# A change to a kernel

A Trainium2 kernel in raw Bass. Each change is traced through the code before it is run; then its result is given, and at the end why.

## The inputs

From the reference program:

~~~python
kernel_name = 'mk_gps_d1_gnn_r8_20bd48'
~~~

The reference program's inputs, by name, type and shape:

~~~text
x: float32 [1250, 768]
src: int32 [41250]
dst: int32 [41250]
edge_type_34: int32 [41250]
L0_gnn_W_rel: float32 [34, 768, 768]
L0_gnn_W_root: float32 [768, 768]
L0_gnn_b_rgcn: float32 [768]
L0_gnn_W_gcn: float32 [768, 768]
L0_gnn_b_gcn: float32 [768]
L0_mix_w_qkv: float32 [768, 768]
L0_mix_temp: float32 [12, 1]
L0_mix_w_out: float32 [768, 768]
L0_mix_b_out: float32 [768]
L0_ffn_g1: float32 [768]
L0_ffn_b1: float32 [768]
L0_ffn_g2: float32 [768]
L0_ffn_b2: float32 [768]
L0_ffn_Wr: float32 [768]
L0_ffn_br: float32 []
L0_ffn_Wq: float32 [768, 768]
L0_ffn_bq: float32 [768]
L0_ffn_Wk: float32 [768, 768]
L0_ffn_bk: float32 [768]
L0_ffn_Wv: float32 [768, 768]
L0_ffn_bv: float32 [768]
L0_ffn_Wo: float32 [768, 768]
L0_ffn_bo: float32 [768]
L0_ffn_Wm: float32 [768, 768]
L0_ffn_bm: float32 [768]
L0_ffn_W1: float32 [768, 384]
L0_ffn_bf1: float32 [384]
L0_ffn_W2: float32 [384, 768]
L0_ffn_bf2: float32 [768]
~~~

## The kernel

This version passes the check below. Parts that the changes do not touch are left out, as marked.

~~~python
from contextlib import ExitStack
import math
import concourse.bass as bass
from concourse import mybir
ALU = mybir.AluOpType
ACT = mybir.ActivationFunctionType
AX = mybir.AxisListType
F32 = mybir.dt.float32
F32R = mybir.dt.float32r
F16 = mybir.dt.float16
I32 = mybir.dt.int32
U32 = mybir.dt.uint32
U16 = mybir.dt.uint16
N, D = 1250, 768
NT, T = 125, 10
KC = D // 128
HALF = D // 2
E = 41250
EC = E // NT
R = 34
NREL = R + 2
EB = 128
G = 2
SBE = EB * G
NSB = 2 * math.ceil((E // SBE + T) / 2)
NSB = 4 * math.ceil(NSB / 4)
NB = NSB * G
PAIRS, PT = NREL // 2, 2 * T
COUNT_PAIRS = math.ceil(NSB / PT)
NSBP = COUNT_PAIRS * PT + 1
NBP = NSBP * G
COUNT_FROM = PAIRS - 1 - COUNT_PAIRS
assert NSBP >= NSB + 2
H, DH = 12, 64
TOP = int(round(0.15 * N))
TH = TOP // 2
FF = 384
FK = FF // 128
EPS = 1e-5
MAGIC = 12582912.0
COLS = [(0, 416), (416, 416), (832, 418)]
SCRATCH = {
    "y": (NREL * N, D),
    "table": (EB * NBP, 4),
    "x1": (N, D),
    "hidden": (N, D),
    "mix": (N, D),
    "hf": (N, D),
    "score": (N,),
    "rank": (N,),
}
class Chain:
    def __init__(self, eng, sem):
        self.eng, self.sem, self.n, self.i, self.per = eng, sem, 0, None, 0
    def __call__(self, ins):
        self.n += 1
        ins.then_inc(self.sem, 1)
        self.wait()
    def wait(self):
        self.eng.wait_ge(self.sem, self.n if self.i is None else self.i * self.per + self.n)
    def enter(self, i, per):
        self.i, self.per, self.start = i, per, self.n
    def leave(self, times):
        assert self.n - self.start == self.per, (self.n - self.start, self.per)
        self.n = self.start + self.per * times
        self.i = None
def build(nc, a, out, scr):
    stack = ExitStack()
    with stack, nc.allow_non_contiguous_dma(reason="bias columns and 1250 scores, a few KB"):
        _build(nc, a, out, scr, stack)
def _build(nc, a, out, scr, top):
    def allocate(ctx, **where):
        def sb(name, shape, dt=F32):
            return ctx.enter_context(nc.sbuf_tensor(name, shape, dt, **where))
        return sb
    live = []
    def sem(name):
        live.append(nc.alloc_semaphore(name=name))
        return live[-1]
    def recycle():
        nc.clear_and_free_semaphores(live)
        live.clear()
        nc.all_engine_barrier()
    def sems(name, n):
        return [sem(f"{name}{i}") for i in range(n)]
    psum = top.enter_context(nc.psum_tensor("psum", [128, 8, 512], F32))
    def wide(slot, rows=NT, w=HALF):
        return psum[0:rows, 2 * slot:2 * slot + 2, 0:w]
# ... lines 89 to 95 left out
    identh = sb0("identh", [128, 128], F16)
    ones = sb0("ones", [128, 128])
    iota16 = sb0("iota16", [128, N], F16)
    dinv = sb0("dinv", [NT, T])
    prefix = sb0("prefix", [NT, NT])
    def stats(dve, link, src, tmp, mv, t):
        for h in range(2):
            ins = nc.vector.bn_stats(tmp[:, t, h * 6:h * 6 + 6], src[:, t, h * HALF:(h + 1) * HALF])
            link(ins)
# ... lines 105 to 109 left out
    def rows_mm(slot, ah, al, wh, wl, cols, kc=KC):
        last = None
        for k in range(kc):
            for h in range(2):
                last = split_mm(psum[0:cols.stop - cols.start, 2 * slot + h, 0:HALF], ah[:, k, cols], al[:, k, cols],
                                wh[:, k, h * HALF:(h + 1) * HALF], wl[:, k, h * HALF:(h + 1) * HALF],
                                k == 0, k == kc - 1)
        return last
    def polish(link, r, v, tmp):
        link(nc.vector.tensor_tensor(tmp, r, r, ALU.mult))
        link(nc.vector.tensor_tensor(tmp, tmp, v, ALU.mult))
        link(nc.vector.tensor_scalar(tmp, tmp, -0.5, 1.5, ALU.mult, ALU.add))
        link(nc.vector.tensor_tensor(r, r, tmp, ALU.mult))
    def norm_block(tag, src_dram, xs, then, sink=None):
        with ExitStack() as ctx:
# ... lines 125 to 128 left out
            ld, st, sq, ch, co = (sem(tag + n) for n in ("loaded", "stats", "sqrt", "chain", "const"))
            block = ctx.enter_context(nc.Block())
            @block.sync
            def _(sp):
                if src_dram is not None:
                    sp.dma_start(xs[:, :, :], tiled(src_dram)).then_inc(ld, 16)
            @block.gpsimd
            def _(pool):
                if tag == "ln_x":
                    nc.gpsimd.memset(ident[:, :], 0.0).then_inc(co, 1)
                    nc.gpsimd.memset(identh[:, :], 0.0).then_inc(co, 1)
                    nc.gpsimd.memset(ones[:, :], 1.0).then_inc(co, 1)
                    pool.iota(iota16[:, :], pattern=[[1, N]], base=0, channel_multiplier=0,
                              allow_small_or_imprecise_dtypes=True).then_inc(co, 1)
                    pool.wait_ge(co, 4)
                    for m in (ident, identh):
# ... lines 145 to 153 left out
            def _(dve):
                link = Chain(dve, ch)
                if src_dram is not None:
                    dve.wait_ge(ld, 16)
# ... lines 158 to 165 left out
    def transpose_block(tag, xs, ah, al):
        with ExitStack() as ctx:
            tr, hi, lo = (sem(tag + n) for n in ("transposed", "high", "low"))
# ... lines 169 to 183 left out
            def _(act):
                for t in range(T):
                    act.wait_ge(tr, t + 1)
                    for h in range(2):
                        nc.scalar.activation(part(ah, t)[:, h], src(t)[:, h], ACT.Copy).then_inc(hi, 1)
            @block.vector
            def _(dve):
                for t in range(T):
                    dve.wait_ge(hi, 2 * t + 2)
                    for h in range(2):
                        nc.vector.tensor_tensor(part(al, t)[:, h], src(t)[:, h], part(ah, t)[:, h].bitcast(F32),
                                                ALU.subtract).then_inc(lo, 1)
    def rows_block(tag, ah, al, weights, sink, kc=KC, loads=(), stores=()):
        with ExitStack() as ctx:
# ... lines 198 to 200 left out
            ld, hi, lo, mm, ev, ch, xt = (sem(tag + n) for n in ("loaded", "high", "low", "product", "taken", "chain", "extra"))
            block = ctx.enter_context(nc.Block())
            J = len(weights)
            @block.sync
            def _(sp):
                for j, w in enumerate(weights):
                    if j:
                        sp.wait_ge(lo, j)
                    sp.dma_start(raw[:, :, :], chunked(w)).then_inc(ld, 16)
                for to, src in loads:
                    sp.dma_start(to, src).then_inc(xt, 16)
                for n, (to, src) in enumerate(stores):
                    sp.wait_ge(ev, T * (len(weights) - 1) + n + 1)
# ... lines 214 to 216 left out
            def _(act):
                for j in range(J):
                    act.wait_ge(ld, 16 * (j + 1))
                    if j:
                        act.wait_ge(mm, T * j)
                    nc.scalar.activation(wh[:, :, :], raw[:, :, :], ACT.Copy).then_inc(hi, 1)
            @block.vector
            def _(dve):
                link = Chain(dve, ch)
                if loads:
                    dve.wait_ge(xt, 16 * len(loads))
                for j in range(J):
                    dve.wait_ge(hi, j + 1)
                    nc.vector.tensor_tensor(wl[:, :, :], raw[:, :, :], wh[:, :, :].bitcast(F32),
                                            ALU.subtract).then_inc(lo, 1)
                    for t in range(T):
                        dve.wait_ge(mm, T * j + t + 1)
                        sink(dve, link, j, t, wide(t % 4)).then_inc(ev, 1)
            @block.tensor
            def _(pe):
                for j in range(J):
                    pe.wait_ge(lo, j + 1)
                    for t in range(T):
# ... lines 240 to 244 left out
                        rows_mm(t % 4, ah, al, wh, wl, slice(t * NT, (t + 1) * NT), kc).then_inc(mm, 1)
    tab, tab_rows = scr["table"], scr["table"].rearrange("(q b) f -> q b f", q=EB)
# ... lines 247 to 250 left out
    tile_of = sbg("tile_of", [1, NSBP], I32)
    records = sbg("records", [EB, max(EC * 5, NBP * 4)])
    rec = records[0:NT, 0:EC * 5].rearrange("p (c f) -> p c f", f=5)
    table = records[:, 0:NBP * 4].rearrange("p (b f) -> p b f", f=4)
    ct = sbg("ct", [NT, T, N], U16)
    cnt = sbg("cnt", [R, N + 2])
# ... lines 257 to 259 left out
    with ExitStack() as ctx:
        xs = allocate(ctx)("xs", [NT, T, D])
        norm_block("ln_x", a["x"], xs, lambda dve, link, t, m, r: link(
            nc.vector.tensor_scalar(xs[:, t, :], xs[:, t, :], m, r, ALU.subtract, ALU.mult)))
        transpose_block("tr_x", xs, ath, atl)
    def order_block():
        with ExitStack() as ctx:
# ... lines 267 to 270 left out
            hot, inc = sb("hot", [NT, T, EC]), sb("inc", [NT, T, EC])
# ... lines 272 to 274 left out
            sbi, sbt = sb("sbi", [1, NSBP]), sb("sbt", [1, NSBP])
            fill = sb("fill", [128, NBP, 4])
            ld, ch, co, tt, px, fl, pr = (sem("ord_" + n) for n in ("loaded", "chain", "const", "total", "prefix", "fill", "prepared"))
            block = ctx.enter_context(nc.Block())
            @block.sync
            def _(sp):
                for f, name in enumerate(("dst", "src", "edge_type_34")):
                    sp.dma_start(raw[:, f, :], a[name].rearrange("(p c) -> p c", p=NT)).then_inc(ld, 16)
                sp.wait_ge(pr, 1)
                sp.dma_start(tab_rows, fill[:, :, :]).then_inc(fl, 16)
                sp.wait_ge(fl, 16)
            @block.gpsimd
            def _(pool):
                pool.iota(sbi[:, :], pattern=[[1, NSBP]], base=0, channel_multiplier=0,
# ... lines 289 to 295 left out
            def _(dve):
                link = Chain(dve, ch)
# ... lines 298 to 301 left out
                dve.wait_ge(ld, 48)
# ... lines 303 to 308 left out
                for k in range(T):
                    link(nc.vector.tensor_scalar(hot[:, k, :], tid[:, :], float(k), None, ALU.is_equal))
                    link(nc.vector.tensor_tensor_scan(inc[:, k, :], one[:, :], hot[:, k, :], 0.0, ALU.mult, ALU.add))
                nc.vector.tensor_copy(total[:, :], inc[:, :, EC - 1]).then_inc(tt, 1)
                link(nc.vector.scalar_tensor_tensor(rec[:, :, 0].bitcast(U32), typ, float(N), src, ALU.mult, ALU.add))
                link(nc.vector.tensor_copy(rec[:, :, 1], src))
                link(nc.vector.scalar_tensor_tensor(rec[:, :, 2], tid[:, :], -float(NT), dst, ALU.mult, ALU.add))
# ... lines 316 to 319 left out
                link(nc.vector.tensor_scalar(nb[:, :], both[:, 1, :], 1.0 / SBE, (SBE - 1.0) / SBE - 0.5 + 0.5 / SBE,
                                             ALU.mult, ALU.add))
                link(nc.vector.tensor_scalar(nb[:, :], nb[:, :], MAGIC, None, ALU.add))
                link(nc.vector.tensor_scalar(nb[:, :], nb[:, :], MAGIC, None, ALU.subtract))
                link(nc.vector.tensor_tensor_scan(cum[:, :], one[:, 0:T], nb[:, :], 0.0, ALU.mult, ALU.add))
                link(nc.vector.tensor_tensor(first[:, :], cum[:, :], nb[:, :], ALU.subtract))
                link(nc.vector.tensor_scalar(off[:, :], first[:, :], float(SBE), -1.0, ALU.mult, ALU.add))
                link(nc.vector.tensor_tensor(off[:, :], off[:, :], both[:, 0, :], ALU.add))
                for k in range(T):
                    dest = pos if k == 0 else tmp
                    link(nc.vector.scalar_tensor_tensor(dest[:, :], inc[:, k, :], off[:, k:k + 1], hot[:, k, :], ALU.add, ALU.mult))
                    if k:
                        link(nc.vector.tensor_tensor(pos[:, :], pos[:, :], tmp[:, :], ALU.add))
                link(nc.vector.tensor_scalar(tmp[:, :], pos[:, :], 1.0 / EB, -0.5 + 0.5 / EB, ALU.mult, ALU.add))
                link(nc.vector.tensor_scalar(tmp[:, :], tmp[:, :], MAGIC, None, ALU.add))
                link(nc.vector.tensor_scalar(tmp[:, :], tmp[:, :], MAGIC, None, ALU.subtract))
                link(nc.vector.scalar_tensor_tensor(pos[:, :], tmp[:, :], -float(EB), pos[:, :], ALU.mult, ALU.add))
                link(nc.vector.scalar_tensor_tensor(rec[:, :, 4].bitcast(U32), pos[:, :], float(NBP), tmp[:, :], ALU.mult, ALU.add))
# ... lines 338 to 340 left out
                link(nc.vector.tensor_copy(tile_of[:, :], sbt[:, :]))
    order_block()
    def relation_block():
        with ExitStack() as ctx:
# ... lines 345 to 350 left out
            cur = [sb(f"c_cur{s}", [EB, G, 4]) for s in range(2)]
            src = [sb(f"c_src{s}", [EB, G, N], F16) for s in range(2)]
            dst = [sb(f"c_dst{s}", [EB, G, NT], F16) for s in range(2)]
            rel = [sb(f"c_rel{s}", [EB, G, R], F16) for s in range(2)]
            deg, tmp = sb("deg", [NT, T]), sb("c_tmp", [NT, T])
            ld, hi, lo, mm, ev = (sem("rel_" + n) for n in ("loaded", "high", "low", "product", "taken"))
            yst, sct, cp = sems("y_stored", 2), sems("scattered", 2), sem("record_copied")
            tl, ch, hot, cm, fl, dg, sq = (sem("cnt_" + n) for n in (
                "table_loaded", "chain", "onehot", "product", "added", "degree", "sqrt"))
            block = ctx.enter_context(nc.Block())
            weights = a["L0_gnn_W_rel"].rearrange("r (k p) n -> r p k n", p=128)
# ... lines 362 to 365 left out
            def _(sp):
                sp.dma_start(raw[:, :, :], weights[0]).then_inc(ld, 16)
                sp.wait_ge(lo, 1)
                sp.dma_start(raw[:, :, :], weights[1]).then_inc(ld, 16)
                def pair(p, row, following):
                    for s in range(2):
# ... lines 372 to 375 left out
                        if following is not None:
                            sp.wait_ge(lo, p * 2 + s + 2)
                            sp.dma_start(raw[:, :, :], following(s)).then_inc(ld, 16)
                def pairs(p0, p1):
                    with sp.Fori(p0, p1) as p:
                        pair(p, lambda n: yv[bass.ds(p * PT + n, 1)].rearrange("a p d -> (a p) d"),
                             lambda s: weights[bass.ds(p * 2 + s + 2, 1)].rearrange("a p k n -> (a p) k n"))
# ... lines 383 to 385 left out
                sp.dma_start(table[:, :, :], tab_rows).then_inc(tl, 16)
# ... lines 387 to 393 left out
            def _(act):
                act.wait_ge(ld, 16)
                nc.scalar.activation(wh[0][:, :, :], raw[:, :, :], ACT.Copy).then_inc(hi, 1)
                def pair(p, last):
                    for n in range(PT):
                        s, t = n // T, n % T
                        act.wait_ge(mm, p * PT + n + 1 + DONE)
                        if n >= 2 or not isinstance(p, int) or p:
                            act.wait_ge(yst[n % 2], p * (PT // 2 * 16) + (n // 2) * 16)
                        nc.scalar.activation(halves(ys[n % 2][:, :]), wide(n % 2), ACT.Copy).then_inc(ev, 1)
                        if t == 0 and not (last and s == 1):
                            act.wait_ge(ld, p * 32 + s * 16 + 32)
                            nc.scalar.activation(wh[1 - s][:, :, :], raw[:, :, :], ACT.Copy).then_inc(hi, 1)
                        if last and n == T:
                            act.wait_ge(ch, NSBP + DEGREES)
                            nc.scalar.activation(dinv[:, :], deg[:, :], ACT.Sqrt).then_inc(sq, 1)
                pair(0, False)
                with act.Fori(1, PAIRS - 1) as p:
# ... lines 412 to 414 left out
            def _(dve):
                def low(s):
                    return nc.vector.tensor_tensor(wl[s][:, :, :], raw[:, :, :], wh[s][:, :, :].bitcast(F32), ALU.subtract)
                link = Chain(dve, ch)
# ... lines 419 to 421 left out
                link(nc.vector.memset(cnt[:, :], 0.0))
                with dve.Fori(0, COUNT_FROM) as p:
# ... lines 424 to 426 left out
                def onehots(s, c):
                    link(nc.vector.tensor_copy(cur[s][:, :, :], table[:, bass.ds(c * G, G), :]))
                    for g in range(G):
                        nc.vector.tensor_scalar(src[s][:, g, :], iota16[:, :], cur[s][:, g, 1:2], None, ALU.is_equal)
                        nc.vector.tensor_scalar(dst[s][:, g, :], iota16[:, 0:NT], cur[s][:, g, 2:3], None, ALU.is_equal)
                        ins = nc.vector.tensor_scalar(rel[s][:, g, :], iota16[:, 0:R], cur[s][:, g, 3:4], None, ALU.is_equal)
                    ins.then_inc(hot, 1)
                def add(c):
                    v = dve.value_load(tile_of[0:1, bass.ds(c, 1)], min_val=0, max_val=T - 1)
                    d = bass.ds(v * NT, NT)
                    dve.wait_ge(cm, c + 1)
                    a8 = ct[:, 0:8, d].rearrange("p (a b) n -> p a b n", a=2)
                    nc.vector.tensor_tensor(a8, a8, psum[0:NT, 4:6, 0:4 * NT].rearrange("p a (b n) -> p a b n", b=4), ALU.add)
                    nc.vector.tensor_tensor(ct[:, 8:10, d], ct[:, 8:10, d],
                                            psum[0:NT, 6, 0:2 * NT].rearrange("p (b n) -> p b n", b=2), ALU.add)
                    nc.vector.tensor_tensor(cnt[:, d], cnt[:, d], psum[0:R, 6, 2 * NT:3 * NT], ALU.add).then_inc(fl, 1)
                    dve.wait_ge(fl, c + 2)
                dve.wait_ge(tl, 16)
                onehots(0, 0)
                with dve.Fori(0, COUNT_PAIRS) as q:
                    link.enter(q, PT)
# ... lines 448 to 453 left out
                    link.leave(COUNT_PAIRS)
# ... lines 455 to 461 left out
                link(nc.vector.tensor_scalar(cnt[:, :], cnt[:, :], 1.0, None, ALU.max))
                link(nc.vector.reciprocal(cnt[:, :], cnt[:, :]))
            @block.tensor
            def _(pe):
                pe.sem_inc(mm, DONE)
                pe.sem_inc(ev, FREE)
                pe.sem_inc(fl, 1)
                def count(s, c):
                    pe.wait_ge(hot, c + 1)
                    pe.wait_ge(fl, c + 1)
                    for g in range(G):
                        for i in range(T):
                            nc.tensor.matmul(psum[0:NT, 4 + i // 4, (i % 4) * NT:(i % 4 + 1) * NT],
                                             src[s][:, g, i * NT:(i + 1) * NT], dst[s][:, g, :],
                                             start=(g == 0 and i % 4 == 0), stop=(g == G - 1), skip_group_check=True)
                        last = nc.tensor.matmul(psum[0:R, 6, 2 * NT:3 * NT], rel[s][:, g, :], dst[s][:, g, :],
                                                start=False, stop=(g == G - 1), skip_group_check=True)
                    last.then_inc(cm, 1)
                def pair(p, c=None, degrees=False):
                    for n in range(PT):
                        s, t = n // T, n % T
                        if t == 0:
                            pe.wait_ge(lo, p * 2 + s + 1)
                        pe.wait_ge(ev, p * PT + n - 1 + FREE)
                        rows_mm(n % 2, ath, atl, wh[s], wl[s], slice(t * NT, (t + 1) * NT)).then_inc(mm, 1)
                        if c is not None:
                            count(n % 2, c * PT + n)
                        if degrees and n == 1:
                            pe.wait_ge(fl, COUNT_PAIRS * PT + 1)
                            for i in range(T):
                                last = nc.tensor.matmul(psum[0:NT, 7, i:i + 1], cnt[:, i * NT:(i + 1) * NT], ones[0:R, 0:1],
                                                        start=True, stop=True)
                            last.then_inc(dg, 1)
                with pe.Fori(0, COUNT_FROM) as p:
                    pair(p)
                with pe.Fori(0, COUNT_PAIRS) as q:
                    pair(q + COUNT_FROM, q)
                pair(PAIRS - 1, degrees=True)
            @block.gpsimd
            def _(pool):
                def scatter(c, s, first):
                    if not first:
                        pool.wait_ge(sct[s], c * 16)
                    nc.gpsimd.tensor_copy(rcur[s][:, :].bitcast(U32),
                                          rec[:, bass.ds(c * 2 + s, 1), :].rearrange("p a f -> p (a f)").bitcast(U32)).then_inc(cp, 1)
                    pool.wait_ge(cp, c * 2 + s + 1)
                    pool.nop(nofuse=True)
                    pool.indirect_dma_start(out=tab, out_offset=bass.IndirectOffsetOnAxis(rcur[s][:, 4:5].bitcast(U32), 0),
                                            in_=rcur[s][:, 0:4], in_offset=None).then_inc(sct[s], 16)
                scatter(0, 0, True)
                scatter(0, 1, True)
                with pool.Fori(1, EC // 2) as c:
                    scatter(c, 0, False)
                    scatter(c, 1, False)
                for s in range(2):
                    pool.wait_ge(sct[s], 16 * (EC // 2))
    relation_block()
    xform.close()
    room = [allocate(top, side="right")(f"room{i}", [128, T * D]) for i in range(1)]
    acc = room[0][0:NT, :].rearrange("p (t d) -> p t d", t=T)
    def gather_block():
# ... lines 523 to 542 stand in the diff
                sp.dma_start(bias[:, :], spread(a["L0_gnn_b_rgcn"], NT)).then_inc(ld, 16)
            @block.gpsimd
            def _(pool):
                def fetch(i, s, first):
                    if not first:
                        pool.wait_ge(mm, (i - 1) * (SL // G) + s // G + 1)
                    nc.gpsimd.tensor_copy(row[s][:, :], table[:, bass.ds(i * SL + s, 1), 0:1].rearrange("p a f -> p (a f)").bitcast(U32)).then_inc(cp, 1)
                    pool.wait_ge(cp, i * SL + s + 1)
                    pool.nop(nofuse=True)
                    pool.indirect_dma_start(out=yg[s][:, :], out_offset=None, in_=y,
                                            in_offset=bass.IndirectOffsetOnAxis(row[s][:, :], 0)).then_inc(gl[s], 16)
                for s in range(SL):
                    fetch(0, s, True)
                with pool.Fori(1, NB // SL) as i:
                    for s in range(SL):
# ... lines 558 to 575 stand in the diff
                    for g in range(G):
                        for part in range(2):
# ... lines 578 to 644 stand in the diff
    with ExitStack() as ctx:
        sb = allocate(ctx)
        hh, hl = sb("h1_high", [128, KC, N], F32R), sb("h1_low", [128, KC, N], F32R)
        transpose_block("tr_h1", acc, hh, hl)
        rows_block("gcn_", hh, hl, [a["L0_gnn_W_gcn"]], lambda dve, link, j, t, rows: nc.vector.tensor_scalar(
            halves(acc[:, t, :]), rows, dinv[:, t:t + 1], None, ALU.mult))
    room.append(allocate(top, side="right")("room1", [128, T * D]))
    gn = room[1][0:NT, :].rearrange("p (t d) -> p t d", t=T)
    def propagate_block():
        with ExitStack() as ctx:
            sb = allocate(ctx)
            ctf = sb("ctf", [NT, T, N])
            bias = sb("p_bias", [NT, D])
            ld, ch, rd, mm, ev = (sem("prop_" + n) for n in ("loaded", "chain", "ready", "product", "taken"))
            block = ctx.enter_context(nc.Block())
            @block.sync
            def _(sp):
                sp.dma_start(bias[:, :], spread(a["L0_gnn_b_gcn"], NT)).then_inc(ld, 16)
            @block.tensor
            def _(pe):
                for t in range(T):
                    pe.wait_ge(rd, t + 1)
                    if t >= 4:
                        pe.wait_ge(ev, t - 3)
                    for i in range(T):
                        for h in range(2):
                            last = nc.tensor.matmul(psum[0:NT, 2 * (t % 4) + h, 0:HALF], ctf[:, i, t * NT:(t + 1) * NT],
                                                    acc[:, i, h * HALF:(h + 1) * HALF], start=(i == 0), stop=(i == T - 1))
                    last.then_inc(mm, 1)
            @block.vector
            def _(dve):
                link = Chain(dve, ch)
                for t in range(T):
                    cols = slice(t * NT, (t + 1) * NT)
                    link(nc.vector.tensor_copy(ctf[:, :, cols], ct[:, :, cols]))
                    nc.vector.tensor_tensor(ctf[:, t, cols], ctf[:, t, cols], ident[0:NT, 0:NT], ALU.add).then_inc(rd, 1)
                dve.wait_ge(ld, 16)
                for t in range(T):
                    dve.wait_ge(mm, t + 1)
                    nc.vector.scalar_tensor_tensor(halves(gn[:, t, :]), wide(t % 4), dinv[:, t:t + 1], halves(bias[:, :]),
                                                   ALU.mult, ALU.add).then_inc(ev, 1)
    propagate_block()
    recycle()
    graph.close()
    w = acc
    def mix_block():
        with ExitStack() as ctx:
            sb = allocate(ctx)
            w2 = sb("w2", [NT, T, D])
# ... lines 694 to 698 left out
            ld, ch, sq, cs, nr, tr, ex, bk, dt = (sem("mix_" + n) for n in (
                "loaded", "chain", "squared", "column_sums", "norms", "transposed", "exp", "back", "dots"))
            lc, pc, dd = sem("mix_logits_done"), sem("mix_pi_done"), sem("mix_dots_in")
            block = ctx.enter_context(nc.Block())
            def per_head(ap):
                return ap.unsqueeze(2).broadcast_to([NT, H, DH])
# ... lines 705 to 707 left out
            def _(sp):
                sp.dma_start(w[:, :, :], tiled(y[(R + 1) * N:(R + 2) * N, :])).then_inc(ld, 16)
                sp.dma_start(temp[:, :], spread(a["L0_mix_temp"].rearrange("h a -> (h a)"), NT)).then_inc(ld, 16)
            @block.tensor
            def _(pe):
                for t in range(T):
                    pe.wait_ge(sq, t + 1)
                    for h in range(2):
                        last = nc.tensor.matmul(psum[0:NT, h, 0:HALF], ones[0:NT, 0:NT], w2[:, t, h * HALF:(h + 1) * HALF],
# ... lines 717 to 727 left out
                for t in range(T):
                    pe.wait_ge(dd, t + 1)
                    for h in range(2):
                        last = nc.tensor.matmul(psum[0:NT, h, 0:HALF], ones[0:NT, 0:NT], w2[:, t, h * HALF:(h + 1) * HALF],
# ... lines 732 to 734 left out
            def _(act):
# ... lines 736 to 738 left out
                nc.scalar.activation(lt[:, :], lt[:, :], ACT.Exp, bias=mx[:, :], accum_out=sm[:, :]).then_inc(nr, 1)
            @block.vector
            def _(dve):
                link = Chain(dve, ch)
                dve.wait_ge(ld, 32)
                for t in range(T):
                    nc.vector.tensor_tensor(w2[:, t, :], w[:, t, :], w[:, t, :], ALU.mult).then_inc(sq, 1)
# ... lines 746 to 749 left out
                for t in range(T):
                    x = tmp[t % 2]
                    link(nc.vector.tensor_tensor(x[:, :], w[:, t, :], scale[:, :], ALU.mult))
                    link(nc.vector.tensor_tensor(x[:, :], x[:, :], x[:, :], ALU.mult))
                    link(nc.vector.tensor_reduce(lg[:, t, :], by_head(x[:, :]), AX.X, ALU.add))
                    nc.vector.tensor_tensor(lg[:, t, :], lg[:, t, :], temp[:, :], ALU.mult).then_inc(lc, 1)
# ... lines 756 to 759 left out
                nc.vector.tensor_scalar(mx[:, :], mx[:, :], -1.0, None, ALU.mult).then_inc(ex, 1)
                dve.wait_ge(nr, 2)
                link(nc.vector.reciprocal(sm[:, :], sm[:, :]))
                link(nc.vector.tensor_scalar(lt[:, :], lt[:, :], sm[:, :], None, ALU.mult))
# ... lines 764 to 766 left out
                nc.vector.tensor_scalar(pt[:, :], lt[:, :], sp2[:, :], None, ALU.mult).then_inc(pc, 1)
# ... lines 768 to 770 left out
                for t in range(T):
                    nc.vector.tensor_tensor(by_head(w2[:, t, :]), by_head(w2[:, t, :]), per_head(pn[:, t, :]), ALU.mult).then_inc(dd, 1)
                    link(nc.vector.tensor_tensor(by_head(w[:, t, :]), by_head(w[:, t, :]), per_head(pi[:, t, :]), ALU.mult))
# ... lines 774 to 776 left out
                link(nc.vector.tensor_scalar(scale[:, :], scale[:, :], -1.0, None, ALU.mult))
                for t in range(T):
                    link(nc.vector.tensor_tensor(w[:, t, :], w[:, t, :], scale[:, :], ALU.mult))
    mix_block()
    with ExitStack() as ctx:
        sb = allocate(ctx)
        hh, hl = sb("mix_high", [128, KC, N], F32R), sb("mix_low", [128, KC, N], F32R)
        transpose_block("tr_mix", w, hh, hl)
        bias = sb("o_bias", [NT, D])
        def sink(dve, link, j, t, rows):
            g = halves(gn[:, t, :])
            link(nc.vector.tensor_tensor(g, g, rows, ALU.add))
            link(nc.vector.tensor_tensor(gn[:, t, :], gn[:, t, :], bias[:, :], ALU.add))
            return nc.vector.tensor_tensor(gn[:, t, :], gn[:, t, :], w[:, t, :], ALU.add)
        rows_block("wout_", hh, hl, [a["L0_mix_w_out"]], sink,
                   loads=[(bias[:, :], spread(a["L0_mix_b_out"], NT)), (w[:, :, :], tiled(a["x"]))],
                   stores=[(scr["x1"][t * NT:(t + 1) * NT, :], gn[:, t, :]) for t in range(T)])
    nrm = gn
    norm_block("ln_h", None, nrm, lambda dve, link, t, m, r: link(
        nc.vector.tensor_scalar(nrm[:, t, :], nrm[:, t, :], m, r, ALU.subtract, ALU.mult)))
    def affine_norm(tag, xs, g, b, store):
        with ExitStack() as ctx:
            sb = allocate(ctx)
            gain, shift = sb(tag + "gain", [NT, D]), sb(tag + "shift", [NT, D])
            gl, st = sem(tag + "gain_loaded"), sem(tag + "stored")
# ... lines 802 to 810 left out
            def then(dve, link, t, m, r):
                link(nc.vector.tensor_scalar(xs[:, t, :], xs[:, t, :], m, r, ALU.subtract, ALU.mult))
                link(nc.vector.tensor_tensor(xs[:, t, :], xs[:, t, :], gain[:, :], ALU.mult))
# ... lines 814 to 823 left out
    def route_block():
        with ExitStack() as ctx:
# ... lines 826 to 833 left out
            sel = sb("sel", [NT, T, TOP])
            nselt = sb("nselt", [128, KC, TOP])
            total, pt, ptb = sb("r_total", [128, 1]), sb("r_pt", [128, KC]), sb("r_ptb", [128, KC, NT])
            ld, ldw, co, ch, zs, ex, sc, sd, rk, rd = (sem("rt_" + n) for n in (
                "loaded", "weights_loaded", "const", "chain", "z", "exp", "scores", "score_rows", "ranks", "rank_rows"))
            po, pd, sl, ns, nd, qd, pw = (sem("rt_" + n) for n in (
                "pooled", "pooled_ready", "selector", "selected", "selected_ready", "queries", "pooled_w"))
            qe = sem("rt_queries_taken")
# ... lines 842 to 844 left out
            def _(sp):
                sp.dma_start(wr[:, :], spread(a["L0_ffn_Wr"], NT)).then_inc(ld, 16)
                sp.dma_start(br[:, :], spread(a["L0_ffn_br"], NT)).then_inc(ld, 16)
                sp.dma_start(bq[:, :], a["L0_ffn_bq"].rearrange("(k p) -> p k", p=128)).then_inc(ld, 16)
# ... lines 849 to 869 left out
            def _(pe):
# ... lines 871 to 880 left out
                for k in range(KC):
                    for h in range(2):
                        last = nc.tensor.matmul(psum[0:NT, 2 + h, 0:HALF], ptb[:, k, :], wm[:, k, h * HALF:(h + 1) * HALF],
                                                start=(k == 0), stop=(k == KC - 1))
                last.then_inc(pw, 1)
                pe.wait_ge(sl, T)
                for k in range(KC):
                    if k >= 2:
                        pe.wait_ge(nd, k - 1)
                    for t in range(T):
                        last = nc.tensor.matmul(psum[:, 4 + k % 2, 0:TOP], nrm[:, t, k * 128:(k + 1) * 128], sel[:, t, :],
# ... lines 892 to 902 left out
            def _(dve):
                link = Chain(dve, ch)
                dve.wait_ge(ld, 48)
                dve.wait_ge(co, 3)
                for t in range(T):
                    link(nc.vector.scalar_tensor_tensor(junk[:, 0:D], nrm[:, t, :], 1.0, wr[:, :], ALU.mult, ALU.mult, accum_out=z[:, t:t + 1]))
# ... lines 909 to 915 left out
                link(nc.vector.tensor_scalar(pt[:, :], psum[:, 0, 0:KC], total[:, :], None, ALU.mult))
                nc.vector.tensor_copy(ptb[:, :, :], pt[:, :].unsqueeze(2).broadcast_to([128, KC, NT])).then_inc(pd, 1)
                dve.wait_ge(sd, 32)
                for t in range(T):
                    link(nc.vector.tensor_scalar(junk[:, :], srow[:, :], score[:, t:t + 1], None, ALU.is_lt, ALU.add, accum_out=rank[:, t:t + 1]))
                    link(nc.vector.tensor_scalar(junk2[:, :], iota[:, :], idx[:, t:t + 1], None, ALU.is_lt))
                    link(nc.vector.scalar_tensor_tensor(junk[:, :], srow[:, :], score[:, t:t + 1], junk2[:, :], ALU.is_equal, ALU.mult, accum_out=ties[:, t:t + 1]))
# ... lines 923 to 925 left out
                for t in range(T):
                    nc.vector.tensor_scalar(sel[:, t, :], iota[:, 0:TOP], rank[:, t:t + 1], None, ALU.is_equal).then_inc(sl, 1)
# ... lines 928 to 933 left out
                for i in range(2):
                    link(nc.vector.tensor_scalar(selt[:, i, :], rrow[:, :], iotaj[:, i:i + 1], None, ALU.is_equal))
# ... lines 936 to 939 left out
    def cols_block(tag, ah, al, weight, oc, bias_dram, sink, kc=KC):
        with ExitStack() as ctx:
# ... lines 942 to 944 left out
            bias = sb(tag + "bias", [128, oc])
            ld, hi, lo, mm, ev = (sem(tag + n) for n in ("loaded", "high", "low", "product", "taken"))
            block = ctx.enter_context(nc.Block())
            @block.sync
            def _(sp):
                sp.dma_start(raw[:, :, :], chunked(weight)).then_inc(ld, 16)
                sp.dma_start(bias[:, :], bias_dram.rearrange("(k p) -> p k", p=128)).then_inc(ld, 16)
            @block.scalar
            def _(act):
                act.wait_ge(ld, 32)
                nc.scalar.activation(wh[:, :, :], raw[:, :, :], ACT.Copy).then_inc(hi, 1)
                for n in range(oc * 3):
                    o, c = n // 3, n % 3
                    act.wait_ge(mm, n + 1)
                    sink(o, slice(COLS[c][0], COLS[c][0] + COLS[c][1]), psum[:, n % 8, 0:COLS[c][1]], bias[:, o:o + 1]).then_inc(ev, 1)
            @block.vector
            def _(dve):
                dve.wait_ge(hi, 1)
                nc.vector.tensor_tensor(wl[:, :, :], raw[:, :, :], wh[:, :, :].bitcast(F32), ALU.subtract).then_inc(lo, 1)
            @block.tensor
            def _(pe):
                pe.wait_ge(lo, 1)
                for n in range(oc * 3):
                    o, (c0, cn) = n // 3, COLS[n % 3]
                    if n >= 8:
                        pe.wait_ge(ev, n - 7)
                    for k in range(kc):
                        f = slice(o * 128, (o + 1) * 128)
                        last = split_mm(psum[:, n % 8, 0:cn], wh[:, k, f], wl[:, k, f],
                                        ah[:, k, c0:c0 + cn], al[:, k, c0:c0 + cn], k == 0, k == kc - 1)
                    last.then_inc(mm, 1)
    v = acc
    kt = room[1][:, 0:KC * N].rearrange("p (k n) -> p k n", k=KC)
    with ExitStack() as ctx:
        sb = allocate(ctx)
        hh, hl = sb("n_high", [128, KC, N], F32R), sb("n_low", [128, KC, N], F32R)
        transpose_block("tr_n", nrm, hh, hl)
        bias = sb("mv_bias", [NT, D])
        def mix_sink(dve, link, j, t, rows):
            link(nc.vector.tensor_tensor(halves(acc[:, t, :]), rows, halves(bias[:, :]), ALU.add))
            link(nc.vector.scalar_tensor_tensor(acc[:, t, :], pooled_w[:, :], score[:, t:t + 1], acc[:, t, :], ALU.mult, ALU.add))
            return nc.vector.tensor_scalar(acc[:, t, :], acc[:, t, :], unrouted[:, t:t + 1], None, ALU.mult)
        rows_block("wm_", hh, hl, [a["L0_ffn_Wm"]], mix_sink, loads=[(bias[:, :], spread(a["L0_ffn_bm"], NT))],
                   stores=[(scr["mix"][t * NT:(t + 1) * NT, :], acc[:, t, :]) for t in range(T)])
        rows_block("wv_", hh, hl, [a["L0_ffn_Wv"]],
                   lambda dve, link, j, t, rows: nc.vector.tensor_tensor(halves(v[:, t, :]), rows, halves(bias[:, :]), ALU.add),
                   loads=[(bias[:, :], spread(a["L0_ffn_bv"], NT))])
        cols_block("wk_", hh, hl, a["L0_ffn_Wk"], KC, a["L0_ffn_bk"],
                   lambda o, cols, got, b: nc.scalar.activation(kt[:, o, cols], got, ACT.Identity, bias=b))
    ctxs = sbk("ctxs", [TH, 2, D])
    def attention_block():
        with ExitStack() as ctx:
# ... lines 997 to 1000 left out
            qk, mxs, ex, tr, tc, pv, cx, ch = (sem("att_" + n) for n in (
                "scores", "max", "exp", "transposed", "copied", "context", "context_taken", "chain"))
# ... lines 1003 to 1006 left out
            def _(pe):
                def scores(u):
# ... lines 1009 to 1013 left out
                    for c, (c0, cn) in enumerate(COLS):
                        last = nc.tensor.matmul(psum[0:TH, 3 * s + c, 0:cn], qt[rows, h // 2, i * TH:(i + 1) * TH],
                                                kt[rows, h // 2, c0:c0 + cn], start=True, stop=True)
# ... lines 1017 to 1038 left out
            def _(act):
                for u in range(U):
# ... lines 1041 to 1044 left out
                    nc.scalar.activation(p[s][:, 0:832].rearrange("p (a n) -> p a n", a=2), psum[0:TH, 3 * s:3 * s + 2, 0:416], ACT.Exp,
                                         bias=nm[:, s, 0:1], scale=0.125, accum_out=sm[:, s, 0:1]).then_inc(ex, 1)
                    nc.scalar.activation(p[s][:, 832:N], psum[0:TH, 3 * s + 2, 0:418], ACT.Exp,
                                         bias=nm[:, s, 0:1], scale=0.125, accum_out=sm[:, s, 1:2]).then_inc(ex, 1)
            @block.vector
            def _(dve):
                link = Chain(dve, ch)
                def maximum(u):
# ... lines 1053 to 1057 left out
                    nc.vector.tensor_scalar(nm[:, s, 0:1], mx[:, s, 0:1], -0.125, None, ALU.mult).then_inc(mxs, 1)
                maximum(0)
                for u in range(U):
# ... lines 1061 to 1072 left out
                    nc.vector.tensor_scalar(ctxs[:, i, h * DH:(h + 1) * DH], psum[0:TH, 3 * s + 2, 440:440 + DH], rs[:, s, 0:1],
                                            None, ALU.mult).then_inc(cx, 1)
    attention_block()
    hf, mixed = gn, acc
    def merge_block():
        with ExitStack() as ctx:
# ... lines 1079 to 1081 left out
            ld, ldh, tr, tc, om, oe, mm, ev, ch, st = (sem("mg_" + n) for n in (
                "loaded", "rows_loaded", "transposed", "copied", "out_product", "out_taken", "merged", "taken", "chain", "stored"))
            block = ctx.enter_context(nc.Block())
            @block.sync
            def _(sp):
                sp.dma_start(wo[:, :, :], chunked(a["L0_ffn_Wo"])).then_inc(ld, 16)
                sp.dma_start(bo[:, :], spread(a["L0_ffn_bo"], TH)).then_inc(ld, 16)
# ... lines 1089 to 1091 left out
            def _(pe):
# ... lines 1093 to 1098 left out
                pe.wait_ge(ld, 32)
# ... lines 1100 to 1106 left out
                for t in range(T):
# ... lines 1108 to 1113 left out
                    last.then_inc(mm, 1)
            @block.vector
            def _(dve):
# ... lines 1117 to 1120 left out
                dve.wait_ge(ld, 32)
# ... lines 1122 to 1124 left out
                for t in range(T):
                    link(nc.vector.tensor_tensor(hf[:, t, :], hf[:, t, :], mixed[:, t, :], ALU.add))
                    dve.wait_ge(mm, t + 1)
# ... lines 1128 to 1131 left out
    with ExitStack() as ctx:
        sb = allocate(ctx)
# ... lines 1134 to 1141 left out
        with ExitStack() as c2:
            hi = sem("f_hi")
            block = c2.enter_context(nc.Block())
            @block.scalar
            def _(act):
                for k in range(FK):
                    nc.scalar.activation(fh[:, k, :], f[:, k, :], ACT.Copy).then_inc(hi, 1)
# ... lines 1149 to 1153 left out
        bias = sb("f2_bias", [NT, D])
# ... lines 1155 to 1183 left out
~~~

## The check

Each version is built for the chip and then run in the instruction-level simulator with its race detector on. The run must end, and the outputs must be finite and agree with the reference within bounds. A version can fail by a data race, a semaphore race, a deadlock, NaN or inf, wrong values, a read of memory that it has not written, or a refusal by the build. The simulator fills memory that was never written with NaN and refuses most reads of bytes that still belong to an earlier tile.

## Change 1, to the kernel above

~~~diff
--- before.py
+++ after.py
@@ -523,20 +523,24 @@
         with ExitStack() as ctx:
             sb = allocate(ctx)
             SL = 4 * G
+            PIECES = 8
             yg = [sb(f"yg{s}", [EB, D]) for s in range(SL)]
             row = [sb(f"row{s}", [EB, 1], U32) for s in range(SL)]
-            cur = [sb(f"g_cur{s}", [EB, G, 4]) for s in range(2)]
-            rel = [sb(f"g_rel{s}", [EB, G, R], F16) for s in range(2)]
+            cur = [sb(f"g_cur{s}", [EB, G, 4]) for s in range(4)]
+            rel = sb("g_rel", [EB, NBP, R], F16)
             relt = [sb(f"g_relt{s}", [R, G, EB], F32R) for s in range(2)]
             parts = sb("inv_parts", [R, 2, N + 2], F32R)
             inv = [sb(f"g_inv{s}", [R, 2, NT + 1], F32R) for s in range(2)]
-            sel = [sb(f"g_sel{s}", [EB, G, NT]) for s in range(2)]
+            sel = [sb(f"g_sel{s}", [EB, G, NT]) for s in range(4)]
             bias = sb("g_bias", [NT, D])
             iota32 = sb("iota32", [EB, NT])
             gl = sems("rows_gathered", SL)
-            cp, ld, ch, hot, trn, rt, vv, sl, mm, fl = (sem("gat_" + n) for n in (
-                "row_copied", "loaded", "chain", "onehot", "transposed", "relation_rows", "weights", "selector", "product", "added"))
+            cp, ld, ch, hot, ip, trn, rt, vv, sl, mm, fl = (sem("gat_" + n) for n in (
+                "row_copied", "loaded", "chain", "onehot", "inverse_parts", "transposed", "relation_rows", "weights",
+                "selector", "product", "added"))
             block = ctx.enter_context(nc.Block())
+            LAST = NSB + 2
+            cuts = [min(NBP, round(NBP * i / PIECES)) for i in range(PIECES + 1)]
             @block.sync
             def _(sp):
                 sp.dma_start(acc[:, :, :], tiled(y[R * N:(R + 1) * N, :])).then_inc(ld, 16)
@@ -558,18 +562,22 @@
                         fetch(i, s, False)
             @block.scalar
             def _(act):
-                with act.Fori(0, NSB // 2 + 1) as p:
+                act.wait_ge(ip, 1)
+                with act.Fori(0, LAST // 2) as p:
                     for s in range(2):
-                        act.wait_ge(trn, p * 2 + s + 1)
+                        n = p * 2 + s
+                        v = act.value_load(tile_of[0:1, bass.ds(n, 1)], min_val=0, max_val=T - 1)
+                        act.wait_ge(trn, n + 1)
+                        nc.scalar.activation(inv[s][:, :, :], parts[:, :, bass.ds(v * NT, NT + 1)].bitcast(F32), ACT.Copy)
                         nc.scalar.activation(relt[s][:, :, :], psum[0:R, 4 + s, 0:G * EB].rearrange("p (g e) -> p g e", g=G),
                                              ACT.Copy).then_inc(rt, 1)
             @block.tensor
             def _(pe):
                 pe.sem_inc(fl, 2)
                 def transposes(s, n):
-                    pe.wait_ge(hot, n + 1)
                     for g in range(G):
-                        last = nc.tensor.matmul(psum[0:R, 4 + s, g * EB:(g + 1) * EB], rel[s][:, g, :], identh[:, :], start=True, stop=True)
+                        last = nc.tensor.matmul(psum[0:R, 4 + s, g * EB:(g + 1) * EB], rel[:, bass.ds(n * G + g, 1), :].rearrange("p a r -> p (a r)"),
+                                                identh[:, :], start=True, stop=True)
                     last.then_inc(trn, 1)
                 def weights(s, n):
                     pe.wait_ge(rt, n + 1)
@@ -578,67 +586,65 @@
                             last = nc.tensor.matmul(psum[:, 6 + s, g * EB:g * EB + NT + 1], relt[s][:, g, :], inv[s][:, part, :],
                                                     start=(part == 0), stop=(part == 1))
                     last.then_inc(vv, 1)
-                def sums(p, q, s, n):
+                def sums(p, q, n):
+                    s = q % 2
                     pe.wait_ge(sl, n + 1)
                     pe.wait_ge(fl, n + 1)
                     for g in range(G):
                         slot = G * q + g
                         pe.wait_ge(gl[slot], p * 16 + 16)
                         for h in range(2):
-                            last = nc.tensor.matmul(psum[0:NT, 2 * s + h, 0:HALF], sel[s][:, g, :], yg[slot][:, h * HALF:(h + 1) * HALF],
+                            last = nc.tensor.matmul(psum[0:NT, 2 * s + h, 0:HALF], sel[q][:, g, :], yg[slot][:, h * HALF:(h + 1) * HALF],
                                                     start=(g == 0), stop=(g == G - 1))
                     last.then_inc(mm, 1)
+                pe.wait_ge(hot, 1)
                 transposes(0, 0)
                 transposes(1, 1)
                 weights(0, 0)
+                transposes(0, 2)
+                weights(1, 1)
+                pe.wait_ge(hot, PIECES)
                 with pe.Fori(0, NSB // 4) as p:
                     for q in range(4):
-                        transposes(q % 2, p * 4 + q + 2)
-                        weights(1 - q % 2, p * 4 + q + 1)
-                        sums(p, q, q % 2, p * 4 + q)
+                        n = p * 4 + q
+                        transposes((q + 1) % 2, n + 3)
+                        weights(q % 2, n + 2)
+                        sums(p, q, n)
             @block.vector
             def _(dve):
                 link = Chain(dve, ch)
-                dve.wait_ge(ld, 32)
+                link(nc.vector.tensor_copy(parts[:, 0, :], cnt[:, :]))
+                nc.vector.tensor_tensor(parts[:, 1, :], cnt[:, :], parts[:, 0, :].bitcast(F32), ALU.subtract).then_inc(ip, 1)
+                for c0, c1 in zip(cuts, cuts[1:]):
+                    nc.vector.tensor_tensor(rel[:, c0:c1, :], table[:, c0:c1, 3:4].broadcast_to([EB, c1 - c0, R]),
+                                            iota16[:, 0:R].unsqueeze(1).broadcast_to([EB, c1 - c0, R]), ALU.is_equal).then_inc(hot, 1)
                 link(nc.vector.tensor_copy(iota32[:, :], iota16[:, 0:NT]))
-                link(nc.vector.tensor_copy(parts[:, 0, :], cnt[:, :]))
-                link(nc.vector.tensor_tensor(parts[:, 1, :], cnt[:, :], parts[:, 0, :].bitcast(F32), ALU.subtract))
-                for t in range(T):
-                    link(nc.vector.tensor_tensor(acc[:, t, :], acc[:, t, :], bias[:, :], ALU.add))
-                def tile_index(n):
-                    return dve.value_load(tile_of[0:1, bass.ds(n, 1)], min_val=0, max_val=T - 1)
-                def prepare(s, n, last_use):
-                    if last_use is not None:
-                        dve.wait_ge(vv, last_use)
-                    link(nc.vector.tensor_copy(cur[s][:, :, :], table[:, bass.ds(n * G, G), :]))
-                    nc.vector.tensor_copy(inv[s][:, :, :], parts[:, :, bass.ds(tile_index(n) * NT, NT + 1)].bitcast(F32))
-                    for g in range(G):
-                        ins = nc.vector.tensor_scalar(rel[s][:, g, :], iota16[:, 0:R], cur[s][:, g, 3:4], None, ALU.is_equal)
-                    ins.then_inc(hot, 1)
-                def select(s, n):
+                def select(q, n):
+                    link(nc.vector.tensor_copy(cur[q][:, :, :], table[:, bass.ds(n * G, G), :]))
                     dve.wait_ge(vv, n + 1)
                     for g in range(G):
-                        ins = nc.vector.scalar_tensor_tensor(sel[s][:, g, :], iota32[:, :], cur[s][:, g, 2:3],
-                                                             psum[:, 6 + s, g * EB:g * EB + NT], ALU.is_equal, ALU.mult)
+                        ins = nc.vector.scalar_tensor_tensor(sel[q][:, g, :], iota32[:, :], cur[q][:, g, 2:3],
+                                                             psum[:, 6 + q % 2, g * EB:g * EB + NT], ALU.is_equal, ALU.mult)
                     ins.then_inc(sl, 1)
                 def add(s, n):
-                    v = tile_index(n)
+                    v = dve.value_load(tile_of[0:1, bass.ds(n, 1)], min_val=0, max_val=T - 1)
                     o = acc[:, bass.ds(v, 1), :].rearrange("p a (h n) -> p (a h) n", h=2)
                     dve.wait_ge(mm, n + 1)
                     nc.vector.tensor_tensor(o, o, wide(s), ALU.add).then_inc(fl, 1)
-                    dve.wait_ge(fl, n + 3)
-                prepare(0, 0, None)
-                prepare(1, 1, None)
                 select(0, 0)
-                with dve.Fori(0, NSB // 2) as p:
-                    link.enter(p, 2)
-                    for s in range(2):
-                        n = p * 2 + s
-                        dve.wait_ge(sl, n + 1)
-                        prepare(s, n + 2, n + 1)
-                        select(1 - s, n + 1)
-                        add(s, n)
-                    link.leave(NSB // 2)
+                select(1, 1)
+                dve.wait_ge(ld, 32)
+                with dve.Fori(0, NSB // 4) as p:
+                    link.enter(p, 4)
+                    for q in range(4):
+                        n = p * 4 + q
+                        select((q + 2) % 4, n + 2)
+                        dve.wait_ge(fl, n + 2)
+                        add(q % 2, n)
+                    link.leave(NSB // 4)
+                dve.wait_ge(fl, NSB + 2)
+                for t in range(T):
+                    nc.vector.tensor_tensor(acc[:, t, :], acc[:, t, :], bias[:, :], ALU.add)
     gather_block()
     def bias_row(ctx, name, src):
         return allocate(ctx)(name, [NT, D]), spread(src, NT)
~~~

### Trace

1. Inventory, in diff order.
 - Allocations: `cur` and `sel` go from 2 to 4 buffers; `rel` becomes one `[EB, NBP, R]` F16 tile. New semaphore `ip`, plus `LAST`, `PIECES`, `cuts`.
 - ACT: waits `ip`, loads the tile index, writes `inv[s]`, then `relt[s]` (banks 4, 5).
 - PE: `transposes` reads `rel` at a dynamic block and drops its `hot` wait. `sums` uses `sel[q]`. The prologue and loop run one step further ahead: `transposes` n+3, `weights` n+2, `sums` n (banks 4/5, 6/7, 0-3).
 - DVE: `parts` and all of `rel` first; `prepare` is removed; `select` runs two ahead; the `fl` waits move; bias is added at the end.

2. Constants. E//SBE = 161, so NSB = 172. COUNT_PAIRS = 9, NSBP = 181, NBP = 362, LAST = 174. `cuts` is 0, 45, 90, ..., 362.

3. Do indices stay in range? `transposes` runs 0, 1, 2, then 3..174; block 2·174+1 = 349 is below 362. ACT runs 87 trips, n = 0..173, and `tile_of` has 181 entries. With v ≤ 9, `parts` columns reach 1125+126 = 1251 of 1252. `weights` reaches 173 and needs `rt` ≥ 174; ACT gives exactly 174. The last `select` is n+2 = 173, needing `vv` ≥ 174, and 174 `weights` are issued. Counts agree.

4. Who writes `rel` before PE reads it? `pe.wait_ge(hot, 1)` covers blocks 0..44, and the prologue reads 0..5. `pe.wait_ge(hot, PIECES)` precedes the loop and covers the rest. The operands are SBUF F32 and F16 broadcasts into F16 on VectorE; small integers are exact in F16. Closed.

5. Is `parts` complete when ACT reads it? The first half goes through `link`, the second carries `.then_inc(ip, 1)`, and `act.wait_ge(ip, 1)` stands before the loop. Closed.

6. Can ACT overwrite `inv[s]` or `relt[s]` while `weights` n-2 still reads them? ACT waits `trn` ≥ n+1, so `transposes` n has completed. PE issues `transposes(0, 2)` after `weights(0, 0)`, and in the loop `transposes` n+3 after `weights` n+1 of the previous trip. The Trainium skill's TensorE page states that matmuls complete in program order, so the increment also covers the earlier `weights`. `inv[s]` has no increment of its own, but the later `relt[s]` on the same FIFO engine carries `rt`. Closed for both buffers.

7. Banks 4/5: `transposes` n+3 overwrites what ACT reads for n+1. The preceding `weights` n+1 waited `rt` ≥ n+2, meaning that ACT read has finished. At the start, `transposes(0, 2)` follows `weights(0, 0)` with `rt` ≥ 1, and `transposes` 3 follows `weights(1, 1)` with `rt` ≥ 2. Ordered.

8. Banks 6/7: can `weights` n+2 overwrite the bank before `select` n has read it? The writer is `psum[:, 6 + s, g * EB:g * EB + NT + 1]` with s = q % 2 and `start=(part == 0)`; the reader is `psum[:, 6 + q % 2, g * EB:g * EB + NT]`. `weights` n and n+2 share a bank.
 - The PE wait that shows `select` n is done is `pe.wait_ge(sl, n + 1)`, inside `sums` n. In the new loop body the order is `transposes` n+3, `weights` n+2, `sums` n. The wait comes after the overwrite.
 - Before `weights` n+2, the latest `sl` wait is in `sums` n-1: `sl` ≥ n, which covers only `select` n-1.
 - In the old order `weights` n+1 came before `sums` n and overwrote the bank of n-1; `sums` n-1 had waited `sl` ≥ n. The extra step of lookahead consumes that margin.

9. Does another chain close it?
 - `rt` ≥ n+3 comes from ACT, which waits for `trn` and `ip`, never for `select` n.
 - `fl` ≥ n, waited in `sums` n-1, means 2 initial plus n-2 adds, so add n-3 is done. DVE issues `select((q + 2) % 4, n + 2)` before add n, so add n-3 implies `select` n-1 only.
 - `gl` comes from gathers; their `mm` wait concerns earlier sums.
 - `vv` is PE's own signal to DVE and orders the read after the old write, not before the new one.
 No line orders it.

10. First trip by hand. PE passes `weights(0, 0)` into bank 6, `transposes(0, 2)` and `weights(1, 1)`, then waits `hot` ≥ 8. DVE's eighth `rel` piece releases it. PE runs `transposes(1, 3)`; `rt` ≥ 3 can already hold, since ACT needed only `trn` ≥ 3; then `weights(0, 2)` writes bank 6. Meanwhile DVE performs the `iota32` copy, the `cur[0]` copy and two products reading bank 6 for `select(0, 0)`. No `sl` wait has occurred on PE at all. The two accesses touch the same bytes of bank 6, partitions 0-127. A middle trip, n = 80: `weights` 82 has behind it only `sl` ≥ 80, while `select` 80 signals 81. At n = 171, `weights` 173 is likewise ahead of the `sl` ≥ 172 wait.

11. Remaining places.
 - `sel[q]` at `select` n+2 replaces n-2: add n-1 waited `mm` ≥ n, past `sums` n-2.
 - Banks 0-3: `sums` n waits `fl` ≥ n+1, so add n-2 has finished.
 - `acc`: `dve.wait_ge(ld, 32)` precedes the adds, `dve.wait_ge(fl, n + 2)` serialises them, and `fl` ≥ 174 precedes the bias.
 - Chain: four links per trip match `link.enter(p, 4)`.
 - Space: `rel` adds about 24 KiB and `sel` 2 KB; with `yg` 24.6 KB, the 30.7 KB room, `ct` 25 KB and the other printed tiles, the block is far below the limit.

12. Forecast. The one fault found is in step 8: PE rewrites banks 6/7 with nothing ordering it after DVE's read, from the first trip onward. The missing ordering is present on every schedule, and the PSUM page of the Trainium skill says that a TensorE write and a VectorE access in one bank and quadrant at once is a collision. The race detector should stop the run there before any output is compared.

Verdict before the run: it fails with a data race (chance of passing: 4 in 100).

### Result

The version failed with a data race.

~~~text
PsumBankConflict: PSUM bank conflict (core 0): DVE READ(psum) and the earlier PE WRITE(psum) both use PSUM bank 6, partitions 0-31, and nothing orders them: the earlier instruction is PE instruction #17012 and engine DVE is only synchronized with PE instructions through #17000.
Prior Instruction I-5648 :  PE Matmult out=[dt.float32@psum_set+3200:[[4096, 128], [1, 126]]] in=[dt.float32r@g_inv0_set+126:[[252, 34], [1, 126]], dt.float32r@g_relt0_set+128:[[256, 34], [1, 128]]] start_tensor_calc=False stop_tensor_calc=True tile_size=(64, 128) tile_position=(0, 0)  update:S[gat_weights]++1
Current Instruction I-5784 : DVE TensorScalarPtr wait:S[gat_weights]>=1 out=[dt.float32@g_sel0_set:[[250, 128], [1, 125]]] in=[dt.float32@iota32_set:[[125, 128], [1, 125]], dt.float32@g_cur0_set+2:[[8, 128], [1, 1]], dt.float32@psum_set+3072:[[4096, 128], [1, 125]]] op0=AluOpType.is_equal reverse0=False op1=AluOpType.mult reverse1=False apply_transpose=False is_tensor_scalar_addr=False is_scalar_tensor_tensor=True is_tensor_tensor_scan=False negate_second_output=False 
~~~

## Trying a fix

Step 8 found this fault. The DVE read is `select(0, 0)` at `gat_weights` >= 1; PE #17012 is `weights(0, 2)`, rewriting bank 6, while DVE is synchronized only through #17000. PE must wait for `select` n before `weights` n+2; a direct `sl` wait keeps the lookahead independent of the gathers.

~~~diff
--- before.py
+++ after.py
@@ -609,4 +609,5 @@
                         n = p * 4 + q
                         transposes((q + 1) % 2, n + 3)
+                        pe.wait_ge(sl, n + 1)
                         weights(q % 2, n + 2)
                         sums(p, q, n)
~~~

The wait makes both products of `select` n finish before `weights` n+2 touches bank 6 or 7. No cycle forms: `select` n needs only `weights` n, and DVE reaches it after add n-3, whose `sums` PE has already issued. At the end `sl` >= 172 is met by `select` 171. Counts and space do not change. The remaining risk is a second race hidden behind the first, in the dynamic `rel` reads or ACT's new writes, although those orderings hold when recounted. Chance of passing: 92 in 100.

The patched version passed the check.

The pass confirms that this wait was the missing order and that no second fault hid behind it for the check; the patched version was not run on a chip. The patch cures the fault: `weights` n+2 can no longer start before `select` n has signalled. It gives up only overlap between those two. Calling `sums` before `weights` in the loop would also supply the order, but would put the gather waits of step n ahead of `weights` n+2. The try's words that the direct wait keeps the lookahead independent of the gathers hold only for those of step n: `weights` n+2 still stands in PE's queue behind the gather waits of `sums` n-1.

## Why change 1 failed

Each extra step of lookahead on a two-bank rotation needs proof that the reused bank has been read. In the passing kernel before the change, `weights` ran one step ahead, and the `sl` wait of the preceding `sums` covered the bank it reused.

A run on a chip could go wrong too: the PSUM page says a TensorE write and a VectorE read of one bank and quadrant at once raises an error, and that the colliding read mostly gets wrong data.

The trace in hindsight. The forecast was right. Steps 8, 9 and 10 decided it, and they hold. The recounted 172, 181, 362, 349 and 174 agree with the code. The space remark in step 11 rests partly on left-out allocations; the patched version, with the same tiles, settles it for the build. Its pass also bears out, in the simulator, the orderings closed in steps 4 to 7 and 11.

To carry over. When a producer that writes a rotation of banks or buffers is moved further ahead, check that a wait before the new write in the producer's own queue, direct or through a chain of other engines, still orders that write after the consumer's last read of the reused bank or buffer.
